# A change to a kernel

A Trainium2 kernel in raw Bass. Each change is traced through the code before it is run; then its result is given, and at the end why.

## The inputs

From the reference program:

~~~python
kernel_name = 'mk_gnn_resnorm_d4_gnn_r8_1d0580'
~~~

The reference program's inputs, by name, type and shape:

~~~text
x: float32 [6250, 64]
src: int32 [206250]
dst: int32 [206250]
edge_attr_16: float32 [206250, 16]
edge_attr_32: float32 [206250, 32]
L0_gnn_W1: float32 [160, 64]
L0_gnn_b1: float32 [64]
L0_gnn_W2: float32 [64, 64]
L0_gnn_b2: float32 [64]
L1_gnn_W_l: float32 [64, 64]
L1_gnn_b_l: float32 [64]
L1_gnn_W_r: float32 [64, 64]
L1_gnn_b_r: float32 [64]
L1_gnn_W_e: float32 [16, 64]
L1_gnn_att: float32 [4, 16]
L1_gnn_bias: float32 [64]
L1_gnn_gamma: float32 [64]
L1_gnn_beta: float32 [64]
L2_gnn_W: float32 [64, 64]
L2_gnn_a: float32 [128]
~~~

## The kernel

This version passes the check below. Parts that the changes do not touch are left out, as marked.

~~~python
import numpy as np
import concourse.bass as bass
from concourse import mybir
from contextlib import ExitStack
F32 = mybir.dt.float32
BF16 = mybir.dt.bfloat16
I32 = mybir.dt.int32
ALU = mybir.AluOpType
ACT = mybir.ActivationFunctionType
AX = mybir.AxisListType.X
P = 128
N = 6250
# ... lines 13 to 15 left out
B = 7
# ... lines 17 to 76 left out
class Batch:
# ... lines 78 to 88 left out
    def exists(self):
        return not isinstance(self.n, int) or 0 <= self.n < NB
    def used(self, back=0):
        return self.n + 1 - back
    def landed(self, dmas=1):
        return (self.turn + 1) * (16 * dmas)
    def fours_landed(self):
        return (self.eights + 1) * 16
    def tiles(self):
        return min(B, ETILES - self.n * B) if isinstance(self.n, int) else B
    def rows_landed(self, index):
        return self.gturn * (16 * B) + 16 * self.tiles() + index * in_slot(self.gq)
    def landed_before(self, dmas=1):
        return self.turn * (16 * dmas)
def wait(eng, sem, count):
    if not isinstance(count, int) or count > 0:
        eng.wait_ge(sem, count)
def over_batches(first, step):
    for n in range(first, NB + 3):
        step(Batch(0, n))
def bc(ap, axis, shape):
    return ap.unsqueeze(axis).to_broadcast(shape)
def load_windows(nc, eng, L, S, win, win_in, b, tiles):
    _, bases = nc.values_load_multi_w_load_instructions(
        S["base_row"][0:1, bass.ds(b.n * B + tiles[0], len(tiles))], engines=[eng.engine], min_val=0, max_val=N,
        skip_runtime_bounds_check_because="they are destinations, which lie in 0..N")
    for j, base in zip(tiles, bases):
        eng.dma_start(win[:, b.q, j, :], L.window_table[bass.ds(base, P), :]).then_inc(win_in[b.q], 16)
def state_of(S, M):
    return S["masks"][:, :, :, :].rearrange("p r a e -> p (r a e)")[0:M, 0:NTP]
def top_of(S, M):
    return S["masks"][:, :, :, :].rearrange("p r a e -> p (r a e)")[0:M, NTP:2 * NTP]
def tail_turns(groups, arrays):
    first = groups[0][0]
    return [(to, (rows, c), (n - first) * B, k, j0, min(512 // k, B - j0)) for to, rows in arrays
            for c, (n, k) in enumerate(groups) for j0 in range(0, B, 512 // k)]
def widen(v, L, wide, tails):
    k, c = wide.shape[0], D // L.heads
    tops = tails[:, :, L.msg:L.row]
    v.tensor_copy(wide[:, :, 0:D].rearrange("n b (h c) -> n b h c", c=c), bc(tops, 3, [k, B, L.heads, c]))
    return v.tensor_copy(wide[:, :, D:L.msg], tops)
def edge_pass(nc, L, S, hist):
    soft = L.heads > 0
    H = L.heads
    ax = L.attr
    sums_after = 2 if soft else 1
    groups = {0: [], 32: [(0, 4), (4, 3)], 16: [(0, 7)]}[ax]
    ctx = ExitStack()
    with ctx:
        def sb(name, shape, dt=F32):
            return ctx.enter_context(nc.sbuf_tensor(f"{L.name}_{name}", shape, dt))
        def pb(name, shape):
            return ctx.enter_context(nc.psum_tensor(f"{L.name}_{name}", shape, F32))
        def sem(name):
            return ctx.enter_context(nc.semaphore(f"{L.name}_{name}"))
        G = sb("G", [P, GQ, B * L.gathered])
        rel = sb("rel", [P, Q, B * P], BF16)
        same = sb("same", [P, Q, B, P])
        out_rows = sb("out_rows", [P, Q, B * L.row])
        Gv = G[:].rearrange("p q (b w) -> p q b w", b=B)
        outv = out_rows[:].rearrange("p q (b w) -> p q b w", b=B)
        relv = rel[:].rearrange("p q (b e) -> p q b e", b=B)
        sums = [pb(f"sums{n}", [P, 512]) for n in range(2)]
        in_psum = pb("in_psum", [P, 2 * 512])
        assert CONSTS % 2 == 0 and CONSTS // 2 <= 2 * 512 - D
        consts, att_of = in_psum[:, 0:CONSTS // 2].bitcast(BF16), in_psum[:, 2 * 512 - D:2 * 512]
        rel_of, lane_of, lanes_of = (consts[:, o:o + w] for o, w in ((0, NT), (LANES, 1), (LANES, D // 2)))
        steps2_of = consts[:, STEPS2:CONSTS].rearrange("p (e k) -> p e k", k=K2)
        if L.window:
            hot = sb("hot", [P, Q, B, P], L.win_dt)
            win = sb("win", [P, Q, B, L.parts * L.window], L.win_dt)
            z = [pb(f"z{n}", [P, 512]) for n in range(2)]
            zs = sb("zs", [P, Q, B * L.window])
            act_out = sb("act_out", [P, Q, B * L.window]) if soft else zs
        if ax:
            attrT = sb("attrT", [P, 2, FOUR, len(groups), P])
        if soft:
            logits = sb("logits", [P, Q, B * H]) if H > 1 else act_out
            edges = sb("edges", [B * H, Q, 2, P])
            segmax = sb("segmax", [B * H, Q, P])
            diff = sb("diff", [P, Q, B * H])
# ... lines 170 to 176 stand in the diff
        if hist:
            count_ps = pb("count_ps", [P, 512])
            one_bf = sb("one_bf", [P, 1], BF16)
            step_edges, step_node = sb("step_edges", [P, SB]), sb("step_node", [P, SB])
            step_hi, step_lo, whole = sb("step_hi", [P, SB]), sb("step_lo", [P, SB]), sb("whole", [P, SB], I32)
            step_in = sb("step_in", [SB, P])
            step_run = sb("step_run", [SB, P])
            step_last = sb("step_last", [SB, P])
            step_carry = sb("step_carry", [P, SB + 1])
            first_tile = sb("first_tile", [1, SB], I32)
            minus_steps = sb("minus_steps", [1, SB])
            minus_lanes = sb("minus_lanes", [1, P])
            tile_lane = sb("tile_lane", [P, PORTION])
            tile_of = S["work"][:, :, :].rearrange("p k f -> p (k f)")[:, 0:PORTION * P].rearrange("p (b e) -> p b e", e=P)
            scratch = S["masks"][:, :, :, :].rearrange("p r a e -> p (r a e)").bitcast(BF16)
            tile_hot, rho = (scratch[:, a * PORTION * P:(a + 1) * PORTION * P].rearrange("p (b e) -> p b e", e=P)
                             for a in range(2))
        build_from, build_end, per_batch, first_octet = BUILD[L.name]
        block_count = (build_end - build_from) * per_batch
        build_ps = pb("build_ps", [P, 512])
        banks = [build_ps, count_ps] if hist else [build_ps]
        build_of = [bank[:, 0:OCTET * HI].rearrange("p (h e) -> p h e", e=OCTET) for bank in banks]
        assert per_batch % len(banks) == 0
        if per_batch:
            ring = 2 * per_batch
            hots = sb("hots", [P, max(ring * OCTET * (P + HI), PORTION * ROW_W if hist else 0)], BF16)
            hot_src = hots[:, 0:ring * OCTET * P].rearrange("p (q g e k) -> p q g e k", q=ring, g=OCTET // K2, k=K2)
            hot_key = hots[:, ring * OCTET * P:ring * OCTET * (P + HI)].rearrange(
                "p (q g e k) -> p q g e k", q=ring, g=OCTET // K2, k=K2)
            area = hots[:, :].bitcast(F32)
        else:
            area = sb("area", [P, TA])
        if hist:
            node_lo, node_hi = (hots[:, o:o + 2 * OCTET * w].rearrange("p (q e w) -> p q e w", q=2, e=OCTET)
                                for o, w in ((0, P), (2 * OCTET * P, HI)))
            step_rows = hots[:, 0:PORTION * ROW_W].rearrange("p (b w) -> p b w", w=ROW_W)
        work, masks = (S[k] for k in ("work", "masks"))
        work = work[:, :, :].rearrange("p k f -> p (k f)")
        masks = masks[:, :, :, :].rearrange("p r a e -> p (r a e)")
        halves = [whole.bitcast(BF16)[:, 0:HALF_W].rearrange("p (h e) -> p h e", e=P) for whole in (masks, work)]
        M = L.msg
        tail_sums, tail_max = work[0:M, 0:TA], work[0:M, TA:2 * TA]
        state, top = state_of(S, M), top_of(S, M)
        fade, gate = masks[0:M, 0:TA], area[0:M, 0:TA]
        tails = masks[:, 0:2 * B * L.row].rearrange("p (c b w) -> p c b w", c=2, b=B)
        wide = masks[:, NTP:NTP + 2 * B * M].rearrange("p (c b w) -> p c b w", c=2, b=B)
        place = work if soft else masks[:, NTP:2 * NTP]
        carried_rows = place[:, 0:RA * L.row].rearrange("p (r w) -> p r w", r=RA)
        turns = tail_turns(PASS_TAILS, [(tail_sums, tails)] + ([(tail_max, wide)] if soft else []))
        rows_back = [(a, r) for a in ((state, top) if soft else (state,)) for r in range(RA)]
        backs = [rows_back[k:k + 512 // M] for k in range(0, len(rows_back), 512 // M)]
        turns_at = PASS_C + 1
        scan_at = turns_at + len(turns)
        backs_at = scan_at + (3 if soft else 1)
        gathered = [S[f"gathered{q}"] for q in range(GQ)]
        rel_in = [sem(f"rel_in{q}") for q in range(Q // 2)]
        stored = [sem(f"stored{q}") for q in range(Q)]
        placed, att_placed = sem("placed"), sem("att_placed")
        masks_made = sem("masks_made")
        written = sem("written")
        sums_made = sem("sums_made")
        sums_copied = sem("sums_copied")
        z_added = sem("z_added")
        act_done = sem("act_done")
        if L.window:
            win_in = [sem(f"win_in{q}") for q in range(Q)]
            hot_made = sem("hot_made")
            z_made = sem("z_made")
        if ax:
            attr_in = [sem(f"attr_in{q}") for q in range(2)]
        if soft:
            edges_in = [sem(f"edges_in{q}") for q in range(Q)]
            below_made = sem("below_made")
            att_done = sem("att_done")
            logits_ready = sem("logits_ready")
            logits_turned = sem("logits_turned")
            prefix_done = sem("prefix_done")
            max_ready = sem("max_ready")
            max_turned = sem("max_turned")
            diff_ready = sem("diff_ready")
# ... lines 257 to 273 left out
        lg_ready = (logits_ready if H > 1 else act_done) if soft else None
# ... lines 275 to 277 left out
        def builds(b):
            return per_batch > 0 and (not isinstance(b.n, int) or build_from <= b.n < build_end)
# ... lines 280 to 293 left out
        def _(sp):
            def load_rel(r):
                if r.exists() and r.c % 2 == 0:
                    wait(sp, masks_made, r.used(Q - 1))
# ... lines 298 to 300 left out
            def step(i):
# ... lines 302 to 304 left out
                if b.exists():
                    if L.window:
                        wait(sp, z_made, b.used(Q))
                        if ax and b.c % FOUR == 0:
                            wait(sp, z_made, b.used(FOUR + 1))
# ... lines 310 to 314 left out
                if o.exists():
                    wait(sp, sums_copied, o.used())
# ... lines 317 to 319 left out
                if o.exists() and builds(o):
# ... lines 321 to 337 left out
                if soft and b.exists():
                    wait(sp, max_ready, b.used(Q))
# ... lines 340 to 398 left out
        def _(pool):
            for n in range(NB):
                b = Batch(0, n)
                wait(pool, z_made, b.used(1 if soft or n < GQ else GQ - 2))
# ... lines 403 to 416 left out
        def _(dve):
            def one_hots(b):
                wait(dve, rel_in[b.q // 2], b.landed())
                wait(dve, z_made, b.used(Q))
# ... lines 421 to 429 left out
            def same_destination(b):
                wait(dve, rel_in[b.q // 2], b.landed())
                wait(dve, sums_made, b.used(Q))
# ... lines 433 to 435 left out
            def add_gathered(b):
                wait(dve, gathered[b.gq], b.rows_landed(L.index))
                wait(dve, z_made, b.used())
                if H == 1:
                    wait(dve, logits_turned, b.used(1))
                if not soft:
                    wait(dve, sums_made, b.used(Q))
# ... lines 443 to 445 left out
                nc.vector.tensor_tensor(total.rearrange("p (b w) -> p b w", w=w),
                                        made.rearrange("p (b w) -> p b w", w=w),
                                        Gv[:, b.gq, :, L.gathered - w:L.gathered], ALU.add).then_inc(z_added, 1)
            def leaky(b):
                wait(dve, below_made, b.used())
                nc.vector.scalar_tensor_tensor(out=act_out[:, b.q, :], in0=zs[:, b.q, :], scalar=1.0 - SLOPE,
                                               in1=z[b.q % 2][:, 0:B * L.window], op0=ALU.mult, op1=ALU.add
                                               ).then_inc(act_done, 1)
            def prefix(b):
                wait(dve, logits_turned, b.used())
# ... lines 456 to 459 left out
                wait(dve, prefix_done, b.used())
                wait(dve, max_turned, b.used(Q))
                nc.vector.tensor_tensor_scan(segmax[:, b.q, ::-1], edges[:, b.q, 1, ::-1], lt_ps[:, ::-1],
                                             0.0, ALU.add, ALU.max).then_inc(max_ready, 1)
            def heads_dot(b):
                wait(dve, act_done, b.used())
# ... lines 466 to 468 left out
                wait(dve, att_done, b.used())
# ... lines 470 to 472 left out
            def subtract_max(b):
                wait(dve, max_turned, b.used())
                wait(dve, weights_ready, b.used(Q))
# ... lines 476 to 478 left out
            def weigh(b):
                wait(dve, weights_ready, b.used())
# ... lines 481 to 502 left out
            def step(i):
                if not soft and (i + 1).exists():
                    one_hots(i + 1)
                p, d = i + (-1), i + (-2)
                if soft and d.exists():
                    subtract_max(d)
                if i.exists():
                    add_gathered(i)
                if soft:
                    if d.exists():
                        weigh(d)
                    if i.exists():
                        leaky(i)
                    if p.exists():
                        prefix(p)
                    if i.exists() and H > 1:
                        heads_dot(i)
                if i.exists():
# ... lines 521 to 524 left out
                if i.exists() and builds(i):
                    for k in range(per_batch):
                        build_hots(i, k)
                if soft and (i + 2).exists():
# ... lines 529 to 625 left out
        def _(act):
            def copy_sums(b):
                wait(act, sums_made, b.used())
                wait(act, stored[b.q], b.landed_before())
                act.activation(outv[:, b.q, :, 0:L.msg],
                               sums[b.q % 2][:, 0:B * L.msg].rearrange("p (b w) -> p b w", b=B), ACT.Copy
                               ).then_inc(sums_copied, 1)
            def nonlinear(b):
                wait(act, z_added, b.used())
                if soft:
                    wait(act, logits_ready if H > 1 else act_done, b.used(Q))
                    act.activation(zs[:, b.q, :], z[b.q % 2][:, 0:B * L.window], ACT.Relu, scale=-1.0
                                   ).then_inc(below_made, 1)
                else:
                    wait(act, sums_made, b.used(Q))
                    act.activation(act_out[:, b.q, :], zs[:, b.q, :], ACT.Relu).then_inc(act_done, 1)
            def exponentiate(b):
                wait(act, diff_ready, b.used())
                wait(act, sums_made, b.used(Q))
                wait(act, stored[b.q], b.landed_before())
                act.activation(outv[:, b.q, :, L.msg:L.row],
                               max_in[(b.q + 1) % 2][:, 0:B * H].rearrange("p (b h) -> p b h", h=H), ACT.Copy)
                act.activation(msg[:, b.q, :, D:D + H],
                               diff[:, b.q, :].rearrange("p (b h) -> p b h", h=H), ACT.Exp)
                act.activation(weight_in[(b.q + 1) % 2], diff[:, b.q, :], ACT.Exp).then_inc(weights_ready, 1)
            def copy_octet(b, k):
                wait(act, blocks_made, octet(b, k + 1))
                at, loops = half_of(b, k)
                h, e = at // HALF_OCTETS, at % HALF_OCTETS * OCTET
                if e == 0:
                    if hist and isinstance(b.n, int):
                        wait(act, edges_summed, len(PORTIONS))
                    if h >= 2:
                        wait(act, blocks_out[h % 2], (loops // 2 + h // 2) * 16)
                act.activation(halves[h % 2][:, :, e:e + OCTET], build_of[at % len(banks)], ACT.Copy).then_inc(blocks_copied, 1)
            def copy_tails(n):
                if 0 <= n - turns_at < len(turns):
                    to, _, t0, k, j0, m = turns[n - turns_at]
                    act.wait_ge(turned, n - turns_at + 1)
                    if n == turns_at and per_batch:
                        act.wait_ge(blocks_out[1], halves_stored(1))
                    act.activation(to[:, t0:t0 + k * B].rearrange("f (n b) -> f b n", b=B)[:, j0:j0 + m, :],
                                   build_ps[0:M, 0:m * k].rearrange("f (b n) -> f b n", b=m), ACT.Copy
                                   ).then_inc(turns_copied, 1)
                if soft and n == scan_at + 1:
                    act.wait_ge(tops_shifted, 1)
                    act.activation(tail_max, tail_max, ACT.Exp)
                    act.activation(fade[:, 1:TA], fade[:, 1:TA], ACT.Exp).then_inc(faded, 1)
                if 0 <= n - backs_at < len(backs):
                    some = backs[n - backs_at]
                    act.wait_ge(back, n - backs_at + 1)
                    for a in (state, top):
                        at = [k for k, (b, _) in enumerate(some) if b is a]
                        if at:
                            part, to = (slice(0, M), slice(0, M)) if a is state else (slice(D, M), slice(M, L.row))
                            k, m, r = at[0], len(at), some[at[0]][1]
                            last = act.activation(
                                carried_rows[:, r:r + m, to],
                                build_ps[:, k * M:(k + m) * M].rearrange("p (r f) -> p r f", r=m)[:, :, part], ACT.Copy)
                    last.then_inc(back_copied, 1)
            def copy_cols(n):
                for h, q, g in step_groups(n):
                    act.wait_ge(groups_made, q + 1)
                    for to, a in ((S["src_lo"][:, q * P:(q + 1) * P], 0), (S["keys"][:, q * P:(q + 1) * P], 1),
                                  (rho[:, g, :], 2)):
                        if h and a == 2:
                            act.wait_ge(tiles_hot, h + 1)
                        act.activation(to, build_ps[:, a * P:(a + 1) * P], ACT.Copy).then_inc(cols_copied, 1)
            def step(i):
                w = i + 2
                if L.window and w.exists():
                    wait(act, z_made, w.used(Q))
                    load_windows(nc, act, L, S, win, win_in, w, range(SP_TILES, B))
                p, d = i + (-1), i + (-2)
                if d.exists() and builds(d):
                    copy_octet(d, per_batch - 1)
                if soft and d.exists():
                    exponentiate(d)
                if L.window and i.exists():
                    nonlinear(i)
                if p.exists() and builds(p):
                    copy_octet(p, 0)
                if isinstance(i.n, int) and i.n - 1 >= turns_at:
                    copy_tails(i.n - 1)
                old = i + (-1 - sums_after)
                if old.exists():
                    copy_sums(old)
                if p.exists() and builds(p):
                    for k in range(1, per_batch - 1):
                        copy_octet(p, k)
                if hist and isinstance(i.n, int):
                    copy_cols(i.n)
            over_batches(-2, step)
        @block.tensor
        def _(pe):
            ident = S["ident"]
            def keep_busy(to, n):
                w = to.shape[1]
                for _ in range(n):
# ... lines 725 to 735 stand in the diff
                if ax:
                    wait(pe, attr_in[b.four], b.fours_landed())
                for t0, nt in groups or [(0, B)]:
                    if ax:
                        g = groups.index((t0, nt))
                        pe.matmul(z[b.q % 2][:, t0 * w:(t0 + nt) * w], attrT[0:nt * ax, b.four, b.c % FOUR, g, :],
                                  S["attr_w"][ax][0:nt * ax, 0:nt * w], start=True, stop=True)
                    for j in range(t0, t0 + nt):
                        for part in range(L.parts):
                            last = pe.matmul(z[b.q % 2][:, j * w:(j + 1) * w], hot[:, b.q, j, :],
                                             win[:, b.q, j, part * w:(part + 1) * w],
                                             start=not ax and part == 0, stop=True, skip_group_check=True)
                last.then_inc(z_made, 1)
            def turn_max(b):
                wait(pe, max_ready, b.used())
                if isinstance(b.n, int):
                    wait(pe, act_done, min(b.n + 2, NB))
                else:
                    wait(pe, act_done, b.used(-1))
                pe.matmul(max_in[(b.q + 1) % 2], segmax[:, b.q, :], ident[0:B * H, 0:mb_cols], start=True, stop=True
                          ).then_inc(max_turned, 1)
            def turn_logits(b):
                wait(pe, lg_ready, b.used())
                wait(pe, max_ready, b.used(1))
# ... lines 760 to 768 stand in the diff
                elif L.window:
# ... lines 770 to 775 stand in the diff
                    elif L.window:
                        rhs = act_out[:, b.q, j * D:(j + 1) * D]
                    else:
                        rhs = Gv[:, b.gq, j, :]
                    last = pe.matmul(sums[b.q % 2][:, j * L.msg:(j + 1) * L.msg], same[:, b.q, j, :], rhs,
                                     start=True, stop=True)
                last.then_inc(sums_made, 1)
            def sum_edges(n):
                for h, (k, m) in enumerate(PORTIONS):
                    if n == KEYS_AT[h] + 1:
                        pe.wait_ge(keys_made, h + 1)
                        for g in range(m):
                            last = pe.matmul(count_ps[:, k + g:k + g + 1], tile_hot[:, g, :], one_bf[:, :], start=True, stop=True)
                        last.then_inc(edges_summed, 1)
            def count_nodes(n):
                g = n - COUNT_AT - 1
                if 0 <= g < len(COUNT_GROUPS):
                    if g == 0:
                        wait(pe, blocks_copied, block_count)
                    pe.wait_ge(nodes_hot, g + 1)
                    m = COUNT_GROUPS[g][1]
                    for e in range(m):
                        last = pe.matmul(count_ps[0:HI, 0:P], node_hi[:, g % 2, e, :], node_lo[:, g % 2, e, :],
                                         start=g == 0 and e == 0, stop=g == len(COUNT_GROUPS) - 1 and e == m - 1,
                                         skip_group_check=True)
                    last.then_inc(nodes_counted, 1)
            def build_octet(b, k):
                if hist and isinstance(b.n, int) and b.n == build_from and k == 0:
                    pe.wait_ge(cols_copied, 3 * SB)
                wait(pe, hots_made, octet(b, k + 1))
                wait(pe, blocks_copied, octet(b, k + 1 - len(banks)))
                if hist and isinstance(b.n, int) and b.n == build_from and k == 1:
                    pe.wait_ge(edges_read, 1)
                to = build_of[half_of(b, k)[0] % len(banks)]
                for e in range(OCTET):
                    g, j = e // K2, e % K2
                    last = pe.matmul(to[:, :, e], hot_src[:, slot(b, k), g, :, j], hot_key[:, slot(b, k), g, :, j],
                                     start=True, stop=True)
                last.then_inc(blocks_made, 1)
            def turn_steps(n):
                if n == 4:
                    pe.wait_ge(step_scanned, 1)
                    pe.transpose(build_ps[:, 0:SB], step_run[:, :], ident[0:SB, 0:SB])
                    pe.matmul(build_ps[:, D:D + SB], step_last[:, :], ident[0:SB, 0:SB], start=True, stop=True
                              ).then_inc(step_turned, 1)
                for h, q, g in step_groups(n):
                    k, m = PORTIONS[h]
                    pe.wait_ge(rows_in, 16 * (k + m))
                    pe.wait_ge(tiles_hot, h + 1)
                    wait(pe, cols_copied, 3 * q)
                    hot_tiles = tile_hot[:, g, :]
                    pe.matmul(build_ps[:, 0:P], step_rows[:, g, 0:P], hot_tiles, start=True, stop=True)
                    pe.matmul(build_ps[:, P:2 * P], step_rows[:, g, P:2 * P], hot_tiles, start=True, stop=True)
                    pe.matmul(build_ps[:, 2 * P:3 * P], step_rows[:, g, 2 * P:3 * P], hot_tiles, start=True, stop=False)
                    pe.matmul(build_ps[:, 2 * P:3 * P], step_rows[:, g, 3 * P:4 * P], hot_tiles, start=False, stop=False)
                    pe.matmul(build_ps[:, 2 * P:3 * P], S["ones"][0:1, :], minus_lanes[:, :], start=False, stop=False)
                    pe.matmul(build_ps[:, 2 * P:3 * P], S["ones"][0:1, :],
                              minus_steps[:, q:q + 1].to_broadcast([1, P]), start=False, stop=True
                              ).then_inc(groups_made, 1)
            def step(i):
                p = i + (-1)
                if p.exists() and builds(p):
# ... lines 838 to 851 stand in the diff
                    if i.n < start:
                        turn_steps(i.n)
                        sum_edges(i.n)
# ... lines 855 to 860 stand in the diff
                if 0 <= n - turns_at < len(turns):
                    _, (rows_in_sbuf, c), _, k, j0, m = turns[n - turns_at]
                    if n == turns_at:
                        pe.wait_ge(tails_in, 16 * len(PASS_TAILS))
                        wait(pe, blocks_copied, block_count)
                    if rows_in_sbuf is wide:
                        pe.wait_ge(wide_made, 1)
                    wait(pe, turns_copied, n - turns_at)
                    for j in range(m):
                        last = pe.transpose(build_ps[0:M, j * k:(j + 1) * k], rows_in_sbuf[0:k, c, j0 + j, 0:M],
                                            ident[0:k, 0:k])
                    last.then_inc(turned, 1)
                if 0 <= n - backs_at < len(backs):
                    pe.wait_ge(scanned, 1)
                    pe.wait_ge(turns_copied, len(turns))
                    wait(pe, back_copied, n - backs_at)
                    for j, (a, r) in enumerate(backs[n - backs_at]):
                        last = pe.transpose(build_ps[:, j * M:(j + 1) * M], a[:, r * P:(r + 1) * P], ident[0:M, 0:M])
                    last.then_inc(back, 1)
            for r in range(RB):
                m = min(P, LANES - r * P)
                pe.transpose(consts[:, r * P:r * P + m], S["rel_bf"][0:m, r, :], S["ident_bf"][0:m, 0:m])
            for k in range(K2):
                o = STEPS2 + k * P
                pe.transpose(consts[:, o:o + P], S["lanes2"][:, k, :], S["ident_bf"][:, :])
            pe.transpose(consts[:, LANES:STEPS2], S["iota"][0:D // 2, :], S["ident_bf"][0:D // 2, 0:D // 2]
                         ).then_inc(placed, 1)
            over_batches(-1, step)
class Chain:
    def __init__(self, eng, sem):
        self.eng, self.sem, self.count = eng, sem, 0
    def __call__(self, instruction):
        instruction.then_inc(self.sem, 1)
        self.count += 1
        self.eng.wait_ge(self.sem, self.count)
def prepare(nc, L, S, A):
    ctx = ExitStack()
    with ctx:
        def sb(name, shape, dt=F32):
            return ctx.enter_context(nc.sbuf_tensor("prep_" + name, shape, dt))
        def sem(name):
            return ctx.enter_context(nc.semaphore("prep_" + name))
        rows = {k: sb(k + "_rows", [P, RB, P], I32) for k in ("src", "dst")}
        f = {k: sb(k + "_f", [P, RB, P]) for k in ("src", "dst", "rel", "hi", "lo")}
        hi_int = sb("hi_int", [P, RB, P], I32)
        rel_bf = S["rel_bf"]
        masks = S["masks"]
        borders = sb("borders", [RB, 2, P], I32)
        next_first = sb("next_first", [RB, P], I32)
        last_before = sb("last_before", [RB, P], I32)
        ends = sb("ends", [RB, P])
        starts = sb("starts", [RB, P])
        one_int = sb("one_int", [1, 2], I32)
        last_a = sb("last_a", [D + HEADS, NT], I32)
        last_b = sb("last_b", [D + HEADS, NT], I32)
        iota_i = sb("iota_i", [P, P], I32)
        lane_i, lane2_i, lane2 = sb("lane_i", [P, 1], I32), sb("lane2_i", [P, 1], I32), sb("lane2", [P, 2])
        tile_rows = S["src_lo"][:, 0:RB * ROW_W].rearrange("p (r w) -> p r w", w=ROW_W)
        tile_no, tile_at = sb("tile_no", [P, RB], I32), sb("tile_at", [P, RB], I32)
        tile_f, pair_f, tile_lo = sb("tile_f", [P, RB]), sb("pair_f", [P, RB]), sb("tile_lo", [P, RB])
        step_i = sb("step_i", [P, SB], I32)
        turned = [ctx.enter_context(nc.psum_tensor(f"prep_turned{n}", [P, SG * P], F32)) for n in range(2)]
        cleared = sem("cleared")
        numbered, tiles_placed, tile_rows_made = sem("numbered"), sem("tiles_placed"), sem("tile_rows_made")
        steps_cleared = sem("steps_cleared")
        chain_v = sem("chain_v")
        chain_g = sem("chain_g")
        edges_in = sem("edges_in")
        params_in = sem("params_in")
        ident_made = sem("ident_made")
        weights_cleared = sem("weights_cleared")
        rows_out, borders_out, bounds_out = sem("rows_out"), sem("borders_out"), sem("bounds_out")
        borders_turned, borders_made, carries_made = sem("borders_turned"), sem("borders_made"), sem("carries_made")
        carries_turned = sem("carries_turned")
        back_in = sem("back_in")
        turned_made = sem("turned_made")
        ones_made, masks_cleared = sem("ones_made"), sem("masks_cleared")
        rel_ready, rel_made = sem("rel_ready"), sem("rel_made")
        src_made, src_copied = sem("src_made"), sem("src_copied")
        x_in = [sem(f"x_in{c}") for c in range(NCH)]
# ... lines 941 to 1054 left out
        def _(dve):
# ... lines 1056 to 1072 left out
            v.tensor_copy(S["ident_bf"][:, :], S["ident"][:, :])
# ... lines 1074 to 1122 left out
            v.tensor_tensor(S["through"][:, :], last_a[:, :], last_b[:, :], ALU.is_equal)
# ... lines 1124 to 1170 left out
class Rank:
    def __init__(self, nc, ctx, S):
        def sb(name, shape, dt=F32):
            return ctx.enter_context(nc.sbuf_tensor("rank_" + name, shape, dt))
        def sem(name):
            return ctx.enter_context(nc.semaphore("rank_" + name))
        self.nc, self.S = nc, S
        self.ones, self.upto, self.before = sb("ones", [HI, P]), sb("upto", [HI, P]), sb("before", [HI, 1])
# ... lines 1179 to 1183 left out
        v, S = self.nc.vector, self.S
# ... lines 1185 to 1208 left out
        ps, S, upto = self.ps, self.S, self.upto
# ... lines 1210 to 1216 left out
        self.nc, self.S, self.jobs = nc, S, jobs
# ... lines 1218 to 1265 left out
        self.nc, self.L, self.S, self.projection = nc, L, S, projection
# ... lines 1267 to 1327 left out
        self.nc, self.L, self.S, self.projection = nc, L, S, projection
# ... lines 1329 to 1332 left out
        H = scored_nodes(self.S)
# ... lines 1334 to 1352 left out
def spread(ap, w):
    return bc(ap, 2, [ap.shape[0], ap.shape[1], w])
def dense(nc, L, S, nxt):
    soft = L.heads > 0
    H, M, K = L.heads, L.msg, KN
    T, C = S["T_" + L.name], S["C_" + L.name]
    ctx = ExitStack()
    with ctx:
        def sb(name, shape, dt=F32):
            return ctx.enter_context(nc.sbuf_tensor(f"{L.name}_d_{name}", shape, dt))
        def sem(name):
            return ctx.enter_context(nc.semaphore(f"{L.name}_d_{name}"))
        node_sums = sb("node_sums", [P, K * L.row])
        sums = node_sums[:, :].rearrange("p (k w) -> p k w", k=K)
# ... lines 1367 to 1371 left out
        through = S["through"][0:M, TA:NT]
# ... lines 1373 to 1488 left out
        def _(pe):
# ... lines 1490 to 1507 left out
            if L.name == "gatv2":
                for src, ps_all, ready, done in ((nodes[:, :, :], bn_ps[0], rows_ready, sum_made),
                                                 (sums[:, :, 0:D], bn_ps[1], bn_squared, squares_made)):
# ... lines 1511 to 1528 left out
        def _(act):
# ... lines 1530 to 1539 left out
            for n, (src, m) in enumerate(backs):
                act.wait_ge(back, n + 1)
                part, to = (slice(0, M), slice(0, M)) if src is state else (slice(D, M), slice(M, L.row))
                act.activation(rows[:, 0:m, to], ps[n % 2][:, 0:m * P].rearrange("p (r f) -> p r f", r=m)[:, :, part],
# ... lines 1544 to 1548 left out
            if L.name == "gatv2":
                for g in range(len(GROUPS)):
                    weights_of(g)
                for c in range(NCH):
                    act.wait_ge(bn_centred, c + 1)
                    act.activation(sums[:, span(c), 0:D], nodes[:, span(c), :], ACT.Square).then_inc(bn_squared, 1)
# ... lines 1555 to 1582 left out
        def _(dve):
# ... lines 1584 to 1607 left out
            def softmax_sums(g):
# ... lines 1609 to 1612 left out
                last_tile, carried, up = sums[:, s, :], into[:, s, :], node_top[:, s, :]
# ... lines 1614 to 1660 left out
            def combine(c):
# ... lines 1662 to 1668 left out
                if L.name == "mlp":
                    v.tensor_tensor(nodes[:, s, :], sums[:, s, :], into[:, s, :], ALU.add).then_inc(summed, 1)
                elif L.name == "gat":
# ... lines 1672 to 1675 left out
                    chain(v.scalar_tensor_tensor(out=sums[:, s, 0:D], in0=nodes[:, s, :], scalar=0.0,
                                                 in1=X[:, s, :], op0=ALU.max, op1=ALU.add))
                    dve.wait_ge(elu_out, c + 1)
                    chain(v.scalar_tensor_tensor(out=nodes[:, s, :], in0=neg[:, s, :], scalar=-1.0,
                                                 in1=sums[:, s, 0:D], op0=ALU.add, op1=ALU.add))
# ... lines 1681 to 1750 left out
        before = m * len(DVE_UNITS) + sum(w < u for w in DVE_UNITS)
# ... lines 1752 to 1756 left out
def soft_layer(nc, L, S, nxt):
    J, CE, SW = len(SOFT_SPANS), CHUNKS_EACH, SPAN_HALVES * P
    ctx = ExitStack()
    with ctx:
        def sb(name, shape, dt=F32):
            return ctx.enter_context(nc.sbuf_tensor(f"gsoft_{name}", shape, dt))
        def pb(name):
            return ctx.enter_context(nc.psum_tensor(f"gsoft_{name}", [P, 512], F32))
        def sem(name):
            return ctx.enter_context(nc.semaphore(f"gsoft_{name}"))
        X, nodes, H = S["X"], S["work"], scored_nodes(S)
# ... lines 1768 to 1780 left out
        tiles, before, gates = S["tiles_by_half"], sb("before", [SB, P]), sb("gates_made", [SB, P])
# ... lines 1782 to 1792 left out
        turned_ps, above = pb("turned_ps"), pb("above")
        open_weight = [pb(f"open_weight{q}") for q in range(2)]
        score_ps = turned_ps
        counted = [pb(f"counted{q}") for q in range(2)]
        acc = [pb(f"acc{q}") for q in range(2)]
# ... lines 1798 to 1883 left out
        def _(pool):
# ... lines 1885 to 1895 left out
            def find_rise(j):
                w, to, r = width(j), fade[:, j % 2, :], bent
                pool.wait_ge(rise_ready, j + 1)
                nc.gpsimd.tensor_tensor(to[:, 1:w], r[:, 1:w], r[:, 0:w - 1], ALU.subtract).then_inc(rise_made, 1)
            def gate_rise(j):
                w, to = width(j), fade[:, j % 2, :]
                pool.wait_ge(rise_made, j + 1)
                nc.gpsimd.tensor_tensor(to[:, 0:w], to[:, 0:w], gate[:, j % 2, 0:w], ALU.add).then_inc(fade_ready, 1)
# ... lines 1904 to 1942 left out
        def _(pe):
# ... lines 1944 to 1973 left out
            def turn_merged(j):
# ... lines 1975 to 1977 left out
                for q in range(SOFT_SPANS[j][1]):
                    last = pe.matmul(turned_ps[:, q * W:(q + 1) * W], joined[:, q * P:(q + 1) * P], features[:, :],
# ... lines 1980 to 1984 left out
            for a in range(2):
                last = pe.matmul(turned_ps[:, a * P:a * P + SB], tiles[:, a * P:(a + 1) * P], ident[0:SB, 0:SB],
# ... lines 1987 to 2008 left out
        def _(act):
# ... lines 2010 to 2027 left out
            for n, m, u in units(0, TIMES):
# ... lines 2029 to 2035 left out
                if (n - LAG - CE - 2) % CE == 0 and u == 0 and 0 <= j < J:
# ... lines 2037 to 2039 left out
                    act.activation(rows[:, j % 2, 0:q * W], turned_ps[:, 0:q * W], ACT.Copy).then_inc(rows_copied, 1)
# ... lines 2041 to 2052 left out
        def _(dve):
            v = nc.vector
            chain = Chain(dve, chain_v)
            def prepare_nodes():
# ... lines 2057 to 2072 left out
                chain(v.tensor_tensor(node_f[:, :], start_of[:, :], turned_ps[:, 0:SB], ALU.subtract))
# ... lines 2074 to 2079 left out
                chain(v.tensor_copy(home_f[:, :], turned_ps[:, P:P + SB]))
                chain(v.tensor_tensor(home_f[:, :], home_f[:, :], turned_ps[:, 0:SB], ALU.subtract))
# ... lines 2082 to 2146 left out
            def find_fade(j):
                w, to, r = width(j), fade[:, j % 2, :], bent
                if j == 0:
                    v.memset(to[:, 0:1], 0.0)
                else:
                    chain(v.tensor_tensor(to[:, 0:1], r[:, 0:1], last_r[:, 0:1], ALU.subtract))
# ... lines 2153 to 2235 left out
def mean_layer(nc, L, S, out):
    H = SB
    ctx = ExitStack()
    with ctx:
        def sb(name, shape, dt=F32):
            return ctx.enter_context(nc.sbuf_tensor(f"{L.name}_{name}", shape, dt))
        def sem(name):
            return ctx.enter_context(nc.semaphore(f"{L.name}_{name}"))
# ... lines 2244 to 2265 left out
        turned_ps = ctx.enter_context(nc.psum_tensor(f"{L.name}_turned_ps", [P, 512], F32))
# ... lines 2267 to 2315 left out
        def _(pe):
# ... lines 2317 to 2326 left out
            for a in range(2):
                last = pe.matmul(turned_ps[:, a * P:a * P + H], tiles[:, a * P:(a + 1) * P], S["ident"][0:H, 0:H],
# ... lines 2329 to 2370 left out
        def _(dve):
# ... lines 2372 to 2388 left out
            chain(v.tensor_scalar(off[:, :], turned_ps[:, 0:H], lane[:, 0:1], None, ALU.subtract))
            chain(v.tensor_tensor(node_f[:, :], start_of[:, :], off[:, :], ALU.subtract))
            v.tensor_copy(node[:, :], node_f[:, :]).then_inc(placed, 1)
            chain(v.tensor_copy(home_f[:, :], turned_ps[:, P:P + H]))
            chain(v.tensor_tensor(home_f[:, :], home_f[:, :], turned_ps[:, 0:H], ALU.subtract))
# ... lines 2394 to 2457 left out
def build(nc, A, out):
    def dram(name, shape, dt=F32):
        return nc.dram_tensor(name, shape, dt, kind="Internal").ap()
# ... lines 2461 to 2467 left out
    with ctx:
        def sb(name, shape, dt=F32):
            return ctx.enter_context(nc.sbuf_tensor(name, shape, dt))
        row = D + 2 * HEADS
        S = {
# ... lines 2473 to 2476 left out
            "ident": sb("ident", [P, P]), "ident_bf": sb("ident_bf", [P, P], BF16),
            "tri": sb("tri", [HI, HI]), "ones": sb("ones", [P, P]), "counts": sb("counts", [HI, P]),
            "through": sb("through", [D + HEADS, NT]), "carry_row": sb("carry_row", [P, RB], I32),
# ... lines 2480 to 2519 left out
def feature_rows(attr, groups, tiles):
    width = attr.shape[1]
# ... lines 2522 to 2528 left out
def kernel(**inputs):
# ... lines 2530 to 2533 left out
    for name in INPUTS:
        a = np.ascontiguousarray(inputs[name])
        arrays["in_" + name] = a
        A[name] = nc.dram_tensor("in_" + name, a.shape, mybir.dt.from_np(a.dtype), kind="ExternalInput").ap()
    for name, rows in (("attr_rows_32", feature_rows(np.asarray(inputs["edge_attr_32"]), 2, 4)),
                       ("attr_rows_16", feature_rows(np.asarray(inputs["edge_attr_16"]), 1, B))):
        arrays["in_" + name] = rows
        A[name] = nc.dram_tensor("in_" + name, rows.shape, F32, kind="ExternalInput").ap()
# ... lines 2542 to 2545 left out
~~~

## The check

Each version is built for the chip and then run in the instruction-level simulator with its race detector on. The run must end, and the outputs must be finite and agree with the reference within bounds. A version can fail by a data race, a semaphore race, a deadlock, NaN or inf, wrong values, a read of memory that it has not written, or a refusal by the build. The simulator fills memory that was never written with NaN and refuses most reads of bytes that still belong to an earlier tile. The race detector takes semaphore waits and drains, with what follows from them, as order. Queue order serves between TensorE's matmuls and transposes, except in the row-tile case below; on another engine it does not order a compute instruction's write after an earlier compute instruction's read, whatever the distance. It also counts as data races, when nothing orders them, two engines on one PSUM bank and 32-partition quadrant, reads included; two matmuls from different row tiles of one tiling mode into one bank and quadrant; and two Pool instructions in which different Q7 cores both read or both write the same 16 partitions, the cores being counted from each operand's start partition. A wait on an engine's compute instruction covers its earlier compute instructions. Most reads of SBUF or PSUM bytes last written under another tensor's name are refused, padding included.

## Change 1, to the kernel above

~~~diff
--- before.py
+++ after.py
@@ -170,7 +170,8 @@
             msg = sb("msg", [P, Q, B, L.msg])
             mb_cols = B * H + B * H % 2
             max_at = B * L.window + B * L.window % 2
-            turned_at = [zb[:, 512 - P:512] for zb in z] if max_at + mb_cols + B * H <= 512 - P else [pb("turned_ps", [P, P])] * 2
+            turned_ps = pb("turned_ps", [P, 512])
+            turned_at, spare_ps = [turned_ps[:, 0:P]] * 2, turned_ps[:, P:512]
             lt_in = [bank[0:B * H, :] for bank in turned_at]
             max_in = [zb[:, max_at:max_at + mb_cols] for zb in z]
             weight_in = [zb[:, max_at + mb_cols:max_at + mb_cols + B * H] for zb in z]
@@ -725,11 +726,9 @@
                     pe.matmul(to.rearrange("p (g e) -> p g e", e=P), S["ident_bf"][:, :],
                               bc(S["ident_bf"][:, :], 1, [P, w // P, P]), start=True, stop=True)
             def make_z(b):
-                wait(pe, act_done if soft else z_added, b.used(2))
-                if not soft:
-                    keep_busy(z[b.q % 2][:, :], 6 if builds(b) else 8)
                 wait(pe, hot_made, b.used())
                 wait(pe, win_in[b.q], b.landed(B))
+                wait(pe, act_done if soft else z_added, b.used(2))
                 if soft:
                     wait(pe, msg_ready, b.used(3))
                 w = L.window
@@ -760,9 +759,6 @@
                 wait(pe, msg_ready, b.used(2))
                 pe.transpose(lt_in[(b.q + 1) % 2], logits[:, b.q, :], ident[:, :]).then_inc(logits_turned, 1)
             def make_sums(b):
-                wait(pe, sums_copied, b.used(2))
-                if not soft:
-                    keep_busy(sums[b.q % 2][:, :], 6 if builds(b) else 12)
                 wait(pe, masks_made, b.used())
                 if soft:
                     wait(pe, msg_ready, b.used())
@@ -770,6 +766,7 @@
                     wait(pe, act_done, b.used())
                 else:
                     wait(pe, gathered[b.gq], b.rows_landed(L.index))
+                wait(pe, sums_copied, b.used(2))
                 for j in range(B):
                     if soft:
                         rhs = msg[:, b.q, j, :]
@@ -838,14 +835,20 @@
                     build_octet(p, 0)
                 if L.window and (i + 1).exists():
                     make_z(i + 1)
+                if soft:
+                    keep_busy(spare_ps[:, :], 5)
                 if p.exists() and builds(p) and per_batch == 4:
                     build_octet(p, 1)
                 if soft and p.exists():
                     turn_max(p)
                 if soft and i.exists():
                     turn_logits(i)
+                if soft:
+                    keep_busy(spare_ps[:, :], 5)
                 if (i + (-sums_after)).exists():
                     make_sums(i + (-sums_after))
+                if soft:
+                    keep_busy(spare_ps[:, :], 5 if p.exists() and builds(p) else 10)
                 if p.exists() and builds(p) and per_batch == 4:
                     build_octet(p, 2)
                 if hist and isinstance(i.n, int):
@@ -855,6 +858,8 @@
                     count_nodes(i.n)
                 if p.exists() and builds(p):
                     build_octet(p, per_batch - 1)
+                if soft:
+                    keep_busy(spare_ps[:, :], 5)
                 if isinstance(i.n, int) and i.n >= turns_at:
                     turn_tails(i.n)
             def turn_tails(n):
~~~

### Trace

1. Hunks in order.
 - Hunk 1 (soft setup): `turned_at` stops choosing between the last 128 columns of `z` and a private [P, P] tensor. It is now always `turned_ps[:, 0:P]`, used twice. The new `turned_ps` is [P, 512] F32, 2 KiB per partition, and `spare_ps = turned_ps[:, P:512]` is its other 384 columns.
 - Hunk 2 (`make_z`): the non-soft `keep_busy` on `z` goes, and the wait on `act_done`/`z_added` moves behind `hot_made` and `win_in`.
 - Hunks 3 and 4 (`make_sums`): the non-soft `keep_busy` on `sums` goes, and the `sums_copied` wait moves to just before the matmuls.
 - Hunk 5 (PE `step`): three `keep_busy(spare_ps[:, :], ...)` calls under `if soft`: after `make_z`, after `turn_logits`, and after `make_sums`.
 - Hunk 6 (PE `step`): a fourth such call before `turn_tails`.

2. Hunk 1, shapes. `lt_in = [bank[0:B * H, :] for bank in turned_at]` still yields a [B*H, 128] view. With `B = 7`, H = 1 gives partitions 0..6, and any H up to 4 stays within 0..27. The view therefore starts at partition 0 and lies in quadrant 0. `pe.transpose(lt_in[...], logits[:, b.q, :], ident[:, :])` writes B*H partitions by 128 columns, which fits. Both entries of `turned_at` are one buffer, so batch n+1 overwrites batch n. `turn_logits` has `wait(pe, max_ready, b.used(1))`, which for n = 1 needs `max_ready` >= 1, the increment on the scan of batch 0. The shared buffer is closed by that wait.

3. Hunk 1, space. The printed full-bank PSUM tensors in a soft windowed pass are `sums` (2), `in_psum` (2), `z` (2), `build_ps` (1) and now `turned_ps` (1), which makes 8 banks, exactly the 16 KiB per partition. A pass with `hist` also has `count_ps`, which would make 9. Whether a soft pass is ever called with `hist` true is decided in lines left out. The old code already had a private `turned_ps` for passes where `z` lacked room. This stays a possible build refusal, not one shown by the printed lines.

4. Hunk 2, order of waits. The three waits in `make_z` are all on PE, before the first write to `z`, and the same counts are required. `wait(pe, act_done if soft else z_added, b.used(2))` still precedes the matmuls, so batch 2 still needs count 1 before reusing `z[0]`. The removed `keep_busy` wrote `z`, and nothing waited on it because it carried no increment. Each later `z` write with `start=True` begins its own group, and those following the attribute matmul that has it add to its product. Nothing depends on the removed writes.

5. Hunks 3 and 4. The `sums_copied` wait moves after the `masks_made`, `msg_ready`, `act_done` and `gathered` waits. Could the new order make a cycle? A PE stall in `make_sums` needs all of these before any increment either way, and no instruction stands between them once the `keep_busy` is gone. The set of conditions before the first matmul is unchanged, so no cycle arises here.

6. Hunk 5, legality of the new operands. In `keep_busy(to, n)`, `w = to.shape[1]` = 384, `to.rearrange("p (g e) -> p g e", e=P)` gives [128, 3, 128], and the moving operand is `ident_bf` broadcast to [128, 3, 128]. That is 384 fp32 columns, inside one bank, in bf16 from SBUF. `ident_bf` is written by `v.tensor_copy(S["ident_bf"][:, :], S["ident"][:, :])` in `prepare`, and the passing code already reads it in the transposes that fill `consts`. The output covers all 128 partitions, so all four quadrants of the `turned_ps` bank are written, quadrant 0 included. The columns are disjoint from `turned_ps[:, 0:P]`, so no data is overwritten. With `start=True` the has_written bits of the bank are cleared, but no accumulation is open on the logits transpose, so the values are unharmed.

7. Does any other engine touch that bank while these matmuls run? The DVE does. In `prefix(b)`: `wait(dve, logits_turned, b.used())`, then partly hidden lines, then `nc.vector.tensor_tensor_scan(segmax[:, b.q, ::-1], edges[:, b.q, 1, ::-1], lt_ps[:, ::-1], 0.0, ALU.add, ALU.max).then_inc(max_ready, 1)`. The binding of `lt_ps` is in an omitted line, but the wait on `logits_turned`, the 128-column shape and the name indicate that it is the `lt_in` view that the transpose writes. So the scan reads quadrant 0 of the `turned_ps` bank.

8. First trips. PE at step 0: `make_z(1)`, `keep_busy` 5, no `turn_max` (p = -1), and `turn_logits(0)`, whose transpose raises `logits_turned` to 1. Straight after it, with no wait, comes `keep_busy(spare_ps[:, :], 5)`. `make_sums(-2)` does not exist, so the third call follows with 10 (p = -1 does not exist). The fourth call adds 5, for 20 matmuls of 384 columns. DVE `prefix(0)` stands in its step 1, after `leaky(1)`, and may start once `logits_turned` >= 1. PE at step 1: `make_z(2)` waits on `act_done` >= 1, `hot_made` and `win_in`. Then `keep_busy` 5 runs. Only afterwards does `turn_max(0)` wait for `max_ready` >= 1, the scan's increment. So no PE wait between `turn_logits(0)` and `turn_max(0)` covers the scan of batch 0.

9. Could some other path order the two? Every `keep_busy` in step 1 precedes the `max_ready` wait on PE, and the matmuls carry no semaphore that the DVE waits on. `prefix(0)` sits behind `leaky(1)`, which needs `below_made` >= 2, from ACT after `z_added` of batch 1, which needs `z_made` >= 2. That was issued before `turn_logits(0)`, so it orders the scan after `make_z(1)` but not after the five matmuls of PE step 1. `make_z(2)` wants `act_done` >= 1 only, which precedes the scan. Nothing orders the DVE read after or before the `keep_busy` ahead of `turn_max(0)`.

10. A middle trip, n = 10, repeats this: after `turn_logits(10)` come the call, `make_sums(8)`, 5 or 10 more, 5 more, then `make_z(11+1)` and 5 more, then `turn_max(10)` with its wait on `max_ready` >= 11. The scan of batch 10 can overlap the last two of these calls. On the last batch, n = NB-1, the calls continue unconditionally and `turn_max` of it comes in the next step, so the overlap stands there too.

11. Is this a counted fault? The Trainium skill's PSUM page says a TensorE write and a VectorE read of one bank and 32-partition quadrant at the same time raise a collision, and that disjoint columns make no difference. The check counts such pairs as data races. In the old code `keep_busy` wrote `z` and `sums` only in non-soft passes, each behind the wait that released the bank. The new calls have no such wait.

12. Hunk 6's call has the same hazard against the scan, and writes no bank that `turn_tails` uses (`build_ps`). It adds no other fault.

13. Weighing. The values would be right, and no deadlock was found. One unsettled risk is the bank count if a soft pass also has `hist`; it would refuse the build before any run, but the printed lines do not show it. The unordered pair of `keep_busy` writes on `spare_ps` and the DVE scan of `lt_ps`, in one bank and quadrant, follows on every batch of every soft pass. The forecast is a data race, a PSUM bank conflict.

Verdict before the run: it fails with a data race (chance of passing: 4 in 100).

### Result

The version failed with a data race.

~~~text
PsumBankConflict: PSUM bank conflict (core 0): DVE READ(gatv2_turned_ps) and the earlier PE WRITE(gatv2_turned_ps) both use PSUM bank 6, partitions 0-31, and nothing orders them: the earlier instruction is PE instruction #12772 and engine DVE is only synchronized with PE instructions through #12752.
Prior Instruction I-72558 :  PE Matmult out=[dt.float32@gatv2_turned_ps_set+128:[[512, 128], [1, 384]]] in=[dt.bfloat16@ident_bf_set:[[128, 128], [0, 3], [1, 128]], dt.bfloat16@ident_bf_set:[[128, 128], [1, 128]]] start_tensor_calc=True stop_tensor_calc=True tile_size=(128, 128) tile_position=(0, 0) 
Current Instruction I-56418 : DVE TensorScalarPtr wait:S[gatv2_edges_in0]>=16 out=[dt.float32@gatv2_turned_ps_set:[[512, 28], [1, 128]]] in=[dt.float32@gatv2_edges_set:[[1024, 28], [1, 128]], 0, dt.float32@gatv2_turned_ps_set:[[512, 28], [1, 128]]] op0=AluOpType.add reverse0=False op1=AluOpType.max reverse1=False apply_transpose=False is_tensor_scalar_addr=False is_scalar_tensor_tensor=True is_tensor_tensor_scan=True negate_second_output=False  update:S[gatv2_prefix_done]++1
~~~

## Trying a fix

Step 9 found this: DVE's scan over 28 partitions of `gatv2_turned_ps` is ordered only through PE #12752, while `keep_busy` is #12772 at offset 128, bank 6. The repair must keep the dummy output out of partitions 0-31; partitions 64-127 serve.

~~~diff
--- before.py
+++ after.py
@@ -172,5 +172,5 @@
             max_at = B * L.window + B * L.window % 2
             turned_ps = pb("turned_ps", [P, 512])
-            turned_at, spare_ps = [turned_ps[:, 0:P]] * 2, turned_ps[:, P:512]
+            turned_at, spare_ps = [turned_ps[:, 0:P]] * 2, turned_ps[P // 2:P, P:512]
             lt_in = [bank[0:B * H, :] for bank in turned_at]
             max_in = [zb[:, max_at:max_at + mb_cols] for zb in z]
@@ -724,5 +724,5 @@
                 w = to.shape[1]
                 for _ in range(n):
-                    pe.matmul(to.rearrange("p (g e) -> p g e", e=P), S["ident_bf"][:, :],
+                    pe.matmul(to.rearrange("p (g e) -> p g e", e=P), S["ident_bf"][:, P // 2:P],
                               bc(S["ident_bf"][:, :], 1, [P, w // P, P]), start=True, stop=True)
             def make_z(b):
~~~

The scan and the logits transpose stay in quadrant 0; every `keep_busy` call now writes quadrants 2 and 3 with 64 stationary columns, so the conflicting pair is gone at all four places. No bank, wait or count is added, and the failing version already built. The remaining risk is the column tile at partition 64, which the builder must derive from the output, or a fault hidden behind the first. Passing is likely. Chance of passing: 86 in 100.

The patched version passed the check.

The run confirms that moving all four `keep_busy` calls to partitions 64-127 ends the conflict, and that the builder accepts 64 stationary columns with an output starting there; the patched version was not run on a chip. It cures the fault, because the fillers and the scans no longer share a quadrant of the bank; no wait, bank or call is added or dropped. It gives up half of the array columns that each dummy matmul fills. Every call passes `spare_ps`, so no other place needs mending. The 28 partitions and the instruction numbers in the try come from the message, not from step 9. Its "must" is too strong: an order between the calls and the scans would also meet the rule.

## Why change 1 failed

The deciding rule, in the check and on the Trainium skill's PSUM page, is that TensorE and VectorE accesses to one bank and 32-partition quadrant need an order, disjoint columns included. Before the change, soft passes made no `keep_busy` calls. The page measured different quadrants of one bank as clean. The failing version can go wrong on a chip where the two accesses overlap: colliding reads mostly return wrong data, with error 1004.

The trace in hindsight. The forecast was right. Steps 7 to 9 decided it, by the true mechanism; step 7 inferred `lt_ps` from left-out lines and named the scan incrementing `max_ready`, whereas the message names the one incrementing `prefix_done`.

Step 9 is false in "Every `keep_busy` in step 1 precedes the `max_ready` wait on PE": only the first of four calls precedes `turn_max(0)`. The race stands through that call and the 20 filler matmuls that follow `turn_logits(0)` in step 0; the 5 before it there are covered by the wait on `logits_turned`.

Step 13's "The values would be right" is false for a chip, where the PSUM page says colliding readers mostly get wrong data.

Step 3's doubt is settled: the build accepted the bank count. The patched version keeps the same [P, 512] tensor.

To carry over. When filler matmuls are put into unused columns of a PSUM bank, check which 32-partition quadrants they write and whether another engine accesses the same bank and quadrant with no order between them; disjoint columns do not separate the two.
